# A change to a kernel

A Trainium2 kernel in raw Bass. Each change is traced through the code before it is run; then its result is given, and at the end why.

## The inputs

From the reference program:

~~~python
kernel_name = 'mk_adaln_d1_jaxref_r8_11a09c'
~~~

The reference program's inputs, by name, type and shape:

~~~text
L0_attn_x: float32 [8, 1024, 128]
L0_attn_mask: int32 [4, 256]
L0_attn_Wq: float32 [128, 128]
L0_attn_bq: float32 [128]
L0_attn_Wk: float32 [128, 128]
L0_attn_bk: float32 [128]
L0_attn_Wv: float32 [128, 128]
L0_attn_bv: float32 [128]
L0_attn_Wo: float32 [128, 128]
L0_attn_bo: float32 [128]
L0_ffn_gate_w: float32 [8, 128]
L0_ffn_lb_bias: float32 [8]
L0_ffn_expert_gate_w: float32 [8, 64, 128]
L0_ffn_expert_up_w: float32 [8, 64, 128]
L0_ffn_expert_down_w: float32 [8, 128, 64]
L0_ffn_shared_gate_w: float32 [128, 128]
L0_ffn_shared_up_w: float32 [128, 128]
L0_ffn_shared_down_w: float32 [128, 128]
L0_c: float32 [8, 128]
L0_wmod: float32 [128, 768]
~~~

## The kernel

This version passes the check below. Parts that the changes do not touch are left out, as marked.

~~~python
from contextlib import ExitStack
import concourse.bass as bass
from concourse import mybir
F32 = mybir.dt.float32
BF16 = mybir.dt.bfloat16
ALU = mybir.AluOpType
ACT = mybir.ActivationFunctionType
AX_X = mybir.AxisListType.X
ts = bass.ts
P = 128
CPB = 8
HEADS, HD = 16, 8
HV = HD + 1
FV = HEADS * HV
KVW = HEADS * HD * HV
THIRDS = [(0, 6), (6, 11), (11, 16)]
UNITS = 5
MASKED_OUT = -1.0e30
LN_EPS = 1e-5
def at(b, c, lag):
    while lag > c:
        b, c = b - 1, c + CPB
    return b, c - lag, b * CPB + (c - lag)
def adaln_block(nc, x_in, wq, bq, wk, bk, wv, bv, wo, bo, gate_w, lb_bias, eg_w, eu_w, ed_w,
                sg_w, su_w, sd_w, cond, wmod, out):
    B, S, D = x_in.shape
    E, I, _ = eg_w.shape
    NCH = B * S // P
    assert D == P and S == CPB * P and E * I == (UNITS - 1) * P and D == HEADS * HD
    XCH = NCH + 2
    TILES = B * 2
    with ExitStack() as ctx:
        def sb(name, shape, dt=F32):
            return ctx.enter_context(nc.sbuf_tensor(name, shape, dt))
        def bank(name):
            return ctx.enter_context(nc.psum_tensor(name, [P, 512], F32))
        def sem(name):
            return ctx.enter_context(nc.semaphore(name))
        x_all = sb("x_all", [P, XCH * P])
# ... lines 40 to 42 left out
        w_o_ga = sb("w_o_ga", [P, P])
# ... lines 44 to 47 left out
        modT = sb("modT", [P, 6, B])
        mod1 = sb("mod1", [P, 2])
        mod2 = sb("mod2", [P, 2])
# ... lines 51 to 64 left out
        ident = sb("ident", [P, P])
        ident_b = sb("ident_b", [P, P], BF16)
        tri = sb("tri", [P, P])
        head_mask = sb("head_mask", [P, FV])
        pick = sb("pick", [E, UNITS - 1, 2, I], BF16)
        ones_b = sb("ones_b", [P, P], BF16)
# ... lines 71 to 79 left out
        gabo_parts = sb("gabo_parts", [P, B * D], BF16)
# ... lines 81 to 87 left out
        rstd = sb("rstd", [P, 2, 4])
        nmr = sb("nmr", [P, 2, 4])
        xn = sb("xn", [P, 2, P])
        xn2 = sb("xn2", [P, 2, P])
        hT = sb("hT", [P, 2, P])
        h2T_w = sb("h2T_w", [P, CPB, P])
        e_qk = sb("e_qk", [P, 2, 2 * P])
        qk = sb("qk", [P, 4, 2 * P])
        v_aug = sb("v_aug", [P, 4, HEADS, HV])
        kv = sb("kv", [P, 2, KVW])
        qT = sb("qT", [P, 2, P])
        s_full = sb("s_full", [P, FV])
        s_bd = sb("s_bd", [P, 2, FV])
        prod = sb("prod", [P, KVW])
        red = sb("red", [P, FV])
        nd = sb("nd", [P, FV])
        den = sb("den", [P, HEADS])
        rec = sb("rec", [P, HEADS])
        val = sb("val", [P, 2, P])
        valT = sb("valT", [P, 2, P])
        logits = sb("logits", [P, NCH * E])
# ... lines 109 to 118 left out
        ps_t = bank("ps_t")
        ps_a = bank("ps_a")
        ps_q = bank("ps_q")
        ps_i = bank("ps_i")
        ps_s = bank("ps_s")
        ps_c = [bank(f"ps_c{k}") for k in range(3)]
# ... lines 125 to 140 left out
        h2T_stored = [sem("h2T_stored0"), sem("h2T_stored1")]
        def split_row(dve, part, row, rows, n, done, base):
            for k in range(3):
                src = row if k == 0 else rest
                nc.vector.tensor_copy(part(k), src[0:rows, 0:n]).then_inc(done, 1)
                dve.wait_ge(done, base + 2 * k + 1)
                if k < 2:
                    nc.vector.tensor_copy(hop[0:rows, 0:n], part(k)).then_inc(done, 1)
                    dve.wait_ge(done, base + 2 * k + 2)
                    nc.vector.tensor_tensor(rest[0:rows, 0:n], src[0:rows, 0:n], hop[0:rows, 0:n],
                                            ALU.subtract).then_inc(s["rest_done"], 1)
                    rest_count[0] += 1
                    dve.wait_ge(s["rest_done"], rest_count[0])
# ... lines 154 to 157 left out
        def pair_par(c):
            return ((c - 1) // 2 + 1) % 2 if c else 0
        def pair_cols(b, c):
            if isinstance(b, int):
                step_no = b * CPB + c
                return (0 if step_no + 2 < NCH else 2), (4 if step_no >= 6 else 2)
            return 0, 4
        def stat_before(pair):
            if isinstance(pair, int):
                return sum(2 if p < 4 or p > NCH // 2 else 4 for p in range(pair))
            return 4 * pair - 8
        def valid(n):
            return not isinstance(n, int) or 0 <= n < NCH
        def wait_count(eng, name, value, cap=None):
            if isinstance(value, int):
                if cap is not None:
                    value = min(value, cap)
                if value <= 0:
                    return
            eng.wait_ge(s[name], value)
        @block.sync
        def _(sp):
            def load(dst, src, done):
                sp.dma_start(dst, src).then_inc(done, 16)
            x_rows = x_in.rearrange("b (c p) d -> b p c d", p=P)
            out_rows = out.rearrange("b (t c p) d -> b t p c d", p=P, c=4)
            def x_batch(b):
                return x_all[:, ts(b, CPB * P)].rearrange("p (c d) -> p c d", d=D)
# ... lines 186 to 208 left out
            def store_h2T(b, half):
                _, _, last = at(b, 4 * half + 3, 0)
                sp.wait_ge(s["h2T_done"], last + 1)
                sp.dma_start(h2T_all[:, bass.ds(b * (CPB * P) + half * 512, 512)],
                             h2T_w[:, 4 * half:4 * half + 4, :]).then_inc(h2T_stored[half], 16)
# ... lines 214 to 228 left out
            def made(ins, wait=True):
                ins.then_inc(s["const_ident"], 1)
                n[0] += 1
                if wait:
                    pool.wait_ge(s["const_ident"], n[0])
# ... lines 234 to 272 left out
            def step(b, c):
                _, c2, n2 = at(b, c, 2)
                if not isinstance(n2, int) or 0 <= n2 < NCH:
                    pool.wait_ge(s["elu_done"], n2 + 1)
                    pool.wait_ge(s["v_done"], n2 + 1)
                    if not isinstance(n2, int) or n2 >= 2:
                        pool.wait_ge(s["C_done"], 3 * n2 - 3)
                    k_b = qk[:, c2 % 4, P:2 * P].rearrange("p (h d o) -> p h d o", h=HEADS, o=1)
                    v_b = v_aug[:, c2 % 4].rearrange("p h (o m) -> p h o m", o=1)
                    shape = [P, HEADS, HD, HV]
                    nc.gpsimd.tensor_tensor(kv[:, c2 % 2, :].rearrange("p (h d m) -> p h d m", h=HEADS, d=HD),
                                            k_b.broadcast_to(shape), v_b.broadcast_to(shape),
                                            ALU.mult).then_inc(s["kv_done"], 1)
                b3, c3, n = at(b, c, 3)
                if valid(n) and c3 < CPB - 1:
                    pool.wait_ge(s["s_read"], 7 * b3 + c3 + 1)
                    wait_count(pool, "inter_done", 7 * b3 + c3 - 1)
                    nc.gpsimd.tensor_tensor(s_bd[:, c3 % 2, :], s_full[:], head_mask[:], ALU.mult)\
                        .then_inc(s["sbd_done"], 1)
                if c % 2 == 0 and (not isinstance(b, int) or b * CPB + c <= NCH + 4):
                    lo, hi = pair_cols(b, c)
                    norm_factors(b * 4 + c // 2 + 1, (c // 2 + 1) % 2, lo, hi)
# ... lines 295 to 303 left out
        def _(pe):
            mm = nc.tensor.matmul
            pe.wait_ge(w_loaded, 160)
            pe.wait_ge(s["const_ident"], 2)
            nc.tensor.transpose(ps_t[:, 0:B], cond_sb[:], ident[0:B, 0:B]).then_inc(s["setup_pe"], 1)
            pe.wait_ge(s["setup_dve"], 3)
            for k in (0, 1, 3, 4):
# ... lines 311 to 319 left out
            def spread_g(k, banks, ready):
                for half in range(2):
                    for b in range(4):
                        last = mm(banks[half][:, ts(b, D)], spread[:, 4 * half + b, :], g8[:, ts(k, D)],
                                  start=True, stop=True)
                last.then_inc(ready, 1)
            def step(b, c):
                b3, c3, n = at(b, c, 3)
                def prefix(k):
                    if valid(n):
                        if k == 0:
                            pe.wait_ge(s["kv_done"], n + 1)
                        wait_count(pe, "qm_done", 3 * n - 2 + k)
                        h0, h1 = THIRDS[k]
                        w = HD * HV
                        mm(ps_c[k][:, 0:(h1 - h0) * w], tri[:], kv[:, c3 % 2, h0 * w:h1 * w],
                           start=True, stop=True).then_inc(s["C_done"], 1)
                prefix(0)
                b5, c5, m = at(b, c, 5)
                if valid(m):
                    pe.wait_ge(s["valT_done"], m + 1)
                    pe.wait_ge(s["woga_done"], b5 + 1)
                    wait_count(pe, "elu_done", m + 4, NCH)
                    wait_count(pe, "v_done", m + 4, NCH)
                    if not valid(m + 3):
                        pe.wait_ge(s["x1_done"], m)
                    mm(ps_a[:, 0:P], ones_b[:], gabo_parts[:, ts(b5, D)], start=True, stop=False)
                    mm(ps_a[:, 0:P], valT[:, c5 % 2, :], w_o_ga[:], start=False, stop=True).then_inc(s["y_done"], 1)
                prefix(1)
                _, c0, a = at(b, c, 0)
                if valid(a):
                    pe.wait_ge(s["xn_done"], a + 1)
                    wait_count(pe, "hT_done", a)
                    wait_count(pe, "h2T_done", a - 7)
                    wait_count(pe, "logits_done", a - 8)
                    nc.tensor.transpose(ps_t[:, 0:P], xn[:, c0 % 2, :], ident[:]).then_inc(s["xnT_done"], 1)
                prefix(2)
                if valid(n):
                    if c3 < CPB - 1:
                        wait_count(pe, "s_read", 7 * b3 + c3)
                        mm(ps_s[:, 0:FV], qk[:, c3 % 4, P:2 * P], v_aug[:, c3 % 4].rearrange("p h m -> p (h m)"),
                           start=(c3 == 0), stop=True, skip_group_check=True).then_inc(s["ktv_done"], 1)
                    if c3 > 0:
                        pe.wait_ge(s["qT_done"], n + 1)
                        pe.wait_ge(s["sbd_done"], 7 * b3 + c3)
                        wait_count(pe, "add_done", 7 * b3 + c3 - 1)
                        mm(ps_i[:, 0:FV], qT[:, c3 % 2, :], s_bd[:, (c3 - 1) % 2, :],
                           start=True, stop=True).then_inc(s["inter_done"], 1)
                _, c2, q = at(b, c, 2)
                if valid(q):
                    pe.wait_ge(s["elu_done"], q + 1)
                    wait_count(pe, "valT_done", q - 2)
                    wait_count(pe, "qT_done", q)
                    nc.tensor.transpose(ps_q[:, 0:P], qk[:, c2 % 4, 0:P], ident[:]).then_inc(s["qT_ps"], 1)
                _, c1, r = at(b, c, 1)
                if valid(r):
                    pe.wait_ge(s["hT_done"], r + 1)
                    wait_count(pe, "x1_done", r - 3)
                    wait_count(pe, "elu_done", r)
                    wait_count(pe, "v_done", r)
                    mm(ps_a[:, 0:3 * P], ones_b[:], bias_parts[:], start=True, stop=False)
                    mm(ps_a[:, 0:3 * P], hT[:, c1 % 2, :], w_qkv[:], start=False, stop=True)\
                        .then_inc(s["qkv_done"], 1)
                _, c4, v = at(b, c, 4)
                if valid(v):
                    pe.wait_ge(s["norm_done"], v + 1)
                    wait_count(pe, "qT_done", v + 3, NCH)
                    if not valid(v + 2):
                        pe.wait_ge(s["valT_done"], v)
                    nc.tensor.transpose(ps_q[:, 0:P], val[:, c4 % 2, :], ident[:]).then_inc(s["valT_ps"], 1)
                _, c8, l = at(b, c, 8)
                _, c7, u = at(b, c, 7)
                if valid(l):
                    pe.wait_ge(s["h2T_done"], l + 1)
                    wait_count(pe, "hT_done", l + 9, NCH)
                    wait_count(pe, "logits_done", l)
                    mm(ps_t[:, 256:256 + E], h2T_w[:, c8, :], rwT[:], start=True, stop=True)\
                        .then_inc(s["logits_ps"], 1)
                if valid(u):
                    pe.wait_ge(s["xn2_done"], u + 1)
                    wait_count(pe, "hT_done", u + 8, NCH)
                    wait_count(pe, "h2T_done", u)
                    nc.tensor.transpose(ps_t[:, 128:256], xn2[:, c7 % 2, :], ident[:]).then_inc(s["xn2T_ps"], 1)
# ... lines 403 to 405 left out
            pe.wait_ge(w2_loaded, 128)
            nc.tensor.transpose(ps_c[0][:, 0:E], raw_r[:], ident[0:E, 0:E]).then_inc(s["setup_pe"], 1)
            step(0, 1)
            step(0, 2)
# ... lines 410 to 417 left out
            for c in range(CPB):
                step(B, c)
            pe.wait_ge(s["qm_done"], 3 * NCH)
            pe.wait_ge(s["x1_done"], NCH)
            pe.wait_ge(s["add_done"], 7 * B)
            pe.wait_ge(s["sbd_done"], 7 * B)
            pe.wait_ge(w2_loaded, 128)
# ... lines 425 to 431 left out
            pe.wait_ge(s["gate_dve"], 21)
            mm(ps_a[:, 0:2 * E], ones_f[:], tot[:], start=True, stop=True).then_inc(s["gate_pe"], 1)
            def choice(b, first):
                pe.wait_ge(s["selw_done"], b + 1)
                if not first:
                    pe.wait_ge(s["selT_done"], b)
                sel_ps = ps_q[:].bitcast(BF16)
                for j in range(CPB):
                    last = nc.tensor.transpose(sel_ps[0:E, ts(j, P)], sel_w[:, ts(j, E)], ident_b[:])
                last.then_inc(s["selT_ps"], 1)
# ... lines 442 to 462 left out
            def down(b, i):
                t, u = divmod(i, UNITS)
                m = b * 10 + i
                pe.wait_ge(s["hid_done"], m + 1)
                if u == 0:
                    wait_count(pe, "ffn_done", 2 * b + t - 1)
                for j in range(4):
                    last = mm(ps_o[t][:, ts(j, P)], hid[:, i % 2, ts(j, P)], dwT[:, u, :],
                              start=(u == 0 and j == 0), stop=(u == UNITS - 1), skip_group_check=True)
                last.then_inc(s["down_done"], 1)
            def expert_row(b, last_row):
                for i in range(10):
                    if not (last_row and i == 9):
                        gate_up(b, i + 1)
                    down(b, i)
# ... lines 478 to 485 left out
        def _(act):
            A = nc.scalar.activation
# ... lines 488 to 494 left out
            act.wait_ge(s["setup_pe"], 3)
            A(g_raw[:], ps_q[0:B, 0:2 * D], ACT.Copy).then_inc(s["setup_act"], 1)
            act.wait_ge(s["setup_dve"], 4)
            def xn1(b, c):
                a_b, a_c, a = b, c, b * CPB + c
                if c == CPB:
                    a_b, a_c, a = b + 1, 0, (b + 1) * CPB
                if isinstance(a, int) and a >= NCH:
                    return
                pair = b * 4 + c // 2
                act.wait_ge(s["ln_done"], pair + 1)
                wait_count(act, "xnT_done", a - 1)
                par, col = (c // 2) % 2, c % 2
                A(xn[:, a_c % 2, :], x_all[:, ts(a, P)], ACT.Identity, bias=nmr[:, par, col:col + 1],
                  scale=rstd[:, par, col:col + 1]).then_inc(s["xn_done"], 1)
            def step(b, c):
                _, c0, a = at(b, c, 0)
                if valid(a):
                    if c == 0:
                        A(mod1[:], modT[:, 0:2, bass.ds(b, 1)].rearrange("p k o -> p (k o)"), ACT.Copy)\
                            .then_inc(s["mod1_done"], 1)
                        act.wait_ge(s["mod1_done"], b + 1)
                    act.wait_ge(s["xnT_done"], a + 1)
                    wait_count(act, "qkv_done", a - 1)
                    A(hT[:, c0 % 2, :], ps_t[:, 0:P], ACT.Identity, bias=mod1[:, 0:1],
                      scale=mod1[:, 1:2]).then_inc(s["hT_done"], 1)
                _, c7, u = at(b, c, 7)
                if valid(u):
                    j = c7 % 2
                    pair = b * 4 + (c - 1) // 2 + 1 if c else b * 4
                    act.wait_ge(s["ln_done"], pair + 1)
                    wait_count(act, "xn2T_ps", u - 1)
                    par = pair_par(c)
                    A(xn2[:, j, :], x_all[:, ts(u, P)], ACT.Identity, bias=nmr[:, par, 2 + j:3 + j],
                      scale=rstd[:, par, 2 + j:3 + j]).then_inc(s["xn2_done"], 1)
                _, c2, q = at(b, c, 2)
                b2 = b - 1 if c < 2 else b
                if valid(q):
                    act.wait_ge(s["qT_ps"], q + 1)
                    bq_, cq_, _ = at(b, c, 4)
                    wait_count(act, "inter_done", 7 * bq_ + cq_)
                    A(qT[:, c2 % 2, :], ps_q[:, 0:P], ACT.Copy).then_inc(s["qT_done"], 1)
                _, c1, r = at(b, c, 1)
                if valid(r):
                    act.wait_ge(s["qkv_done"], r + 1)
                    bk_, ck_, old = at(b, c, 5)
                    wait_count(act, "ktv_done", 7 * bk_ + min(ck_ + 1, 7))
                    wait_count(act, "kv_done", r - 3)
                    A(v_aug[:, c1 % 4, :, 0:HD], ps_a[:, 2 * P:3 * P].rearrange("p (h m) -> p h m", m=HD),
                      ACT.Copy).then_inc(s["v_done"], 1)
                    wait_count(act, "elu_done", r - 1)
                    A(e_qk[:, c1 % 2, :], ps_a[:, 0:2 * P], ACT.Exp, bias=neg1[:]).then_inc(s["exp_done"], 1)
                b3, c3, n = at(b, c, 3)
                if valid(n) and c3 < CPB - 1:
                    act.wait_ge(s["ktv_done"], 7 * b3 + c3 + 1)
                    wait_count(act, "sbd_done", 7 * b3 + c3)
                    A(s_full[:], ps_s[:, 0:FV], ACT.Copy).then_inc(s["s_read"], 1)
                _, c4, v = at(b, c, 4)
                if valid(v):
                    act.wait_ge(s["valT_ps"], v + 1)
                    wait_count(act, "y_done", v - 1)
                    A(valT[:, c4 % 2, :], ps_q[:, 0:P], ACT.Copy).then_inc(s["valT_done"], 1)
                _, c8, l = at(b, c, 8)
                if valid(l):
                    act.wait_ge(s["logits_ps"], l + 1)
                    if valid(u):
                        act.wait_ge(s["xn2T_ps"], u + 1)
                    A(logits[:, ts(l, E)], ps_t[:, 256:256 + E], ACT.Copy).then_inc(s["logits_done"], 1)
                if valid(u):
                    b7, _, _ = at(b, c, 7)
                    if c7 == 0:
                        A(mod2[:], modT[:, 3:5, bass.ds(b7, 1)].rearrange("p k o -> p (k o)"), ACT.Copy)\
                            .then_inc(s["mod2_done"], 1)
                        act.wait_ge(s["mod2_done"], b7 + 1)
                    act.wait_ge(s["xn2T_ps"], u + 1)
                    if not isinstance(b7, int) or b7 > 0:
                        act.wait_ge(h2T_stored[c7 // 4], b7 * 16)
                    A(h2T_w[:, c7, :], ps_t[:, 128:256], ACT.Identity, bias=mod2[:, 0:1],
                      scale=mod2[:, 1:2]).then_inc(s["h2T_done"], 1)
                xn1(b, c + 1)
            xn1(0, 0)
# ... lines 576 to 578 left out
            A(ga_bc[:, 512:1024], ps_s[:], ACT.Copy)
            A(rwT[:], ps_c[0][:, 0:E], ACT.Copy).then_inc(s["setup_act"], 1)
            for c in range(1, CPB):
                step(0, c)
# ... lines 583 to 587 left out
            act.wait_ge(s["gate_pe"], 1)
            A(gwT[:, 0:4, :].rearrange("p u d -> p (u d)"), ps_c[0][:], ACT.Copy).then_inc(s["gate_act"], 1)
            A(uwT[:, 0:4, :].rearrange("p u d -> p (u d)"), ps_c[1][:], ACT.Copy).then_inc(s["gate_act"], 1)
            A(dwT[:, 4, :], ps_i[:, 256:384], ACT.Copy)
            A(gwT[:, 4, :], ps_i[:, 0:128], ACT.Copy)
            A(uwT[:, 4, :], ps_i[:, 128:256], ACT.Copy).then_inc(s["gate_act"], 1)
            act.wait_ge(s["gate_dve"], 1)
            A(gl[1][:], gl[0][:], ACT.Exp, scale=-1.0).then_inc(s["gate_act"], 1)
# ... lines 596 to 599 left out
            def choice(b):
                act.wait_ge(s["selT_ps"], b + 1)
                A(selT[:, ts(b, CPB * P)], ps_q[0:E, :].bitcast(BF16), ACT.Copy).then_inc(s["selT_done"], 1)
            with act.Fori(0, B) as b:
                choice(b)
            def expert_row(b):
                for i in range(10):
                    m = b * 10 + i
                    masks = i + 1 - (i + 1) // UNITS
                    act.wait_ge(s["g_done"], b * 18 + i + 1 + masks)
                    wait_count(act, "hid_done", m - 1)
                    A(silu_g[:, i % 2, :], ps_g[i % 2][:], ACT.Silu).then_inc(s["silu_done"], 1)
# ... lines 612 to 615 left out
        def _(dve):
            V = nc.vector
# ... lines 618 to 620 left out
            V.memset(bias_parts[:], 0.0)
            V.memset(gabo_parts[:], 0.0).then_inc(s["dve_const"], 1)
            V.memset(minus_1[:], -1.0)
            V.memset(eps[:], LN_EPS)
            V.memset(half_m[:], -0.5).then_inc(s["dve_const"], 1)
            def statistics(lo, hi, chunks):
                for col in range(lo, hi):
                    V.bn_stats(st[:, col, :], x_all[:, ts(chunks[col], P)]).then_inc(s["stat_done"], 1)
            def mean_var(par, lo, hi):
                for col in range(lo, hi):
                    V.bn_aggr(agg[:, par, col, :], st[:, col, :]).then_inc(s["agg_done"], 1)
            def step(b, c):
                is_reg = not isinstance(b, int)
                no = b * CPB + c
                b3, c3, n = at(b, c, 3)
                if valid(n):
                    q = qk[:, c3 % 4, 0:P]
                    wait_count(dve, "red_done", n)
                    for k, (h0, h1) in enumerate(THIRDS):
                        dve.wait_ge(s["C_done"], 3 * n + k + 1)
                        rows = (h1 - h0) * HD
                        V.tensor_tensor(prod[:, h0 * HD * HV:h1 * HD * HV].rearrange("p (r m) -> p r m", m=HV),
                                        ps_c[k][:, 0:rows * HV].rearrange("p (r m) -> p r m", m=HV),
                                        q[:, h0 * HD:h1 * HD].rearrange("p (r o) -> p r o", o=1)
                                        .broadcast_to([P, rows, HV]), ALU.mult).then_inc(s["qm_done"], 1)
                b5, c5, m = at(b, c, 5)
                if valid(m):
                    dve.wait_ge(s["y_done"], m + 1)
                    V.tensor_tensor(x_all[:, ts(m, P)], ps_a[:, 0:P], x_all[:, ts(m, P)], ALU.add)\
                        .then_inc(s["x1_done"], 1)
                    if c5 == CPB - 1 and (is_reg or b < B):
                        V.tensor_tensor(w_o_ga[:], w_o[:], ga_bc[:, ts(b, D)], ALU.mult).then_inc(s["woga_done"], 1)
                pairs = c % 2 == 0 and (is_reg or no <= NCH + 4)
                if pairs:
                    lo, hi = pair_cols(b, c)
                    if hi == 4:
                        dve.wait_ge(s["x1_done"], no - 4)
                    pair = b * 4 + c // 2 + 1
                    dve.wait_ge(s["agg_done"], stat_before(pair))
                    statistics(lo, hi, [no + 2, no + 3, no - 6, no - 5])
                    dve.wait_ge(s["stat_done"], stat_before(pair) + hi - lo)
                    wait_count(dve, "ln_done", pair - 1)
                    if not valid(n):
                        mean_var((c // 2 + 1) % 2, lo, hi)
                if valid(n):
                    dve.wait_ge(s["qm_done"], 3 * n + 3)
                    V.tensor_reduce(red[:].rearrange("p (h m) -> p h m", m=HV),
                                    prod[:].rearrange("p (h d m) -> p h m d", d=HD, m=HV), AX_X, ALU.add)\
                        .then_inc(s["red_done"], 1)
                    if pairs:
                        mean_var((c // 2 + 1) % 2, lo, hi)
                _, c1, r = at(b, c, 1)
                if valid(r):
                    dve.wait_ge(s["exp_done"], r + 1)
                    bo_, co_, old = at(b, c, 5)
                    wait_count(dve, "kv_done", r - 3)
                    wait_count(dve, "ktv_done", 7 * bo_ + min(co_ + 1, 7))
                    wait_count(dve, "qT_ps", r - 3)
                    V.scalar_tensor_tensor(out=qk[:, c1 % 4, :], in0=e_qk[:, c1 % 2, :], scalar=1.0,
                                           in1=ps_a[:, 0:2 * P], op0=ALU.min, op1=ALU.max).then_inc(s["elu_done"], 1)
                if valid(n):
                    src = red
                    dve.wait_ge(s["red_done"], n + 1)
                    if c3 > 0:
                        dve.wait_ge(s["inter_done"], 7 * b3 + c3)
                        V.tensor_tensor(nd[:], ps_i[:, 0:FV], red[:], ALU.add).then_inc(s["add_done"], 1)
                        src = nd
                    if c3 > 0:
                        dve.wait_ge(s["add_done"], 7 * b3 + c3)
                    num = src[:].rearrange("p (h m) -> p h m", m=HV)
                    V.tensor_scalar(den[:], num[:, :, HD], 1e-6, None, ALU.add).then_inc(s["den_done"], 1)
                    dve.wait_ge(s["den_done"], n + 1)
                    V.reciprocal(rec[:], den[:]).then_inc(s["rec_done"], 1)
                    dve.wait_ge(s["rec_done"], n + 1)
                    wait_count(dve, "valT_ps", n - 1)
                    V.tensor_tensor(val[:, c3 % 2, :].rearrange("p (h m) -> p h m", m=HD), num[:, :, 0:HD],
                                    rec[:].rearrange("p (h o) -> p h o", o=1).broadcast_to([P, HEADS, HD]),
                                    ALU.mult).then_inc(s["norm_done"], 1)
# ... lines 699 to 702 left out
            dve.wait_ge(s["setup_act"], 1)
            V.tensor_scalar(condT[:, 0, :], condT[:, 0, :], 1.0, None, ALU.add).then_inc(s["setup_dve"], 1)
            dve.wait_ge(s["setup_dve"], 1)
            V.reciprocal(condT[:, 1, :], condT[:, 0, :]).then_inc(s["setup_dve"], 1)
            dve.wait_ge(s["setup_dve"], 2)
            V.tensor_tensor(condT[:, 2, :], ps_t[:, 0:B], condT[:, 1, :], ALU.mult).then_inc(s["setup_dve"], 1)
            dve.wait_ge(s["setup_act"], 2)
            V.tensor_scalar(modT[:, 1, :], modT[:, 1, :], 1.0, None, ALU.add)
# ... lines 711 to 733 left out
                    V.tensor_tensor(w_o_ga[:], w_o[:], ga_bc[:, 0:D], ALU.mult).then_inc(s["woga_done"], 1)
# ... lines 735 to 745 left out
            def link(ins):
                ins.then_inc(s["gate_dve"], 1)
                n[0] += 1
                dve.wait_ge(s["gate_dve"], n[0])
            def by_chunk(t):
                return t.rearrange("p (n e) -> p n e", e=E)
            def over_e(t):
                return t.rearrange("p (n o) -> p n o", o=1).broadcast_to([P, NCH, E])
# ... lines 754 to 783 left out
            def choice(b):
                wait_count(dve, "selT_ps", b)
                V.tensor_copy(sel_w[:], sel_m1[:, ts(b, CPB * E)]).then_inc(s["selw_done"], 1)
# ... lines 787 to 801 left out
            def finish(tile, b, t):
                dve.wait_ge(s["down_done"], UNITS * (tile + 1))
                wait_count(dve, "fin_done", tile)
                V.tensor_tensor(ffn[:].rearrange("p (j d) -> p j d", d=D),
                                ps_o[t][:].rearrange("p (j d) -> p j d", d=D),
                                gb_bc[:, ts(b, D)].rearrange("p (o d) -> p o d", o=1).broadcast_to([P, 4, D]),
                                ALU.mult).then_inc(s["ffn_done"], 1)
                dve.wait_ge(s["ffn_done"], tile + 1)
                xs = x_all[:, bass.ds(b * (CPB * P) + t * 512, 512)]
                V.tensor_tensor(xs, xs, ffn[:], ALU.add).then_inc(s["fin_done"], 1)
            def expert_row(b):
                for i in range(10):
                    m = b * 10 + i
                    dve.wait_ge(s["silu_done"], m + 1)
                    dve.wait_ge(s["u_done"], m + 1)
                    wait_count(dve, "down_done", m - 1)
                    V.tensor_tensor(hid[:, i % 2, :], silu_g[:, i % 2, :], ps_u[i % 2][:], ALU.mult)\
                        .then_inc(s["hid_done"], 1)
                    if i == 1 and (not isinstance(b, int) or b > 0):
                        finish(2 * b - 1, b - 1, 1)
                    if i == 6:
                        finish(2 * b, b, 0)
# ... lines 824 to 827 left out
_INS = ['L0_attn_x', 'L0_attn_Wq', 'L0_attn_bq', 'L0_attn_Wk', 'L0_attn_bk', 'L0_attn_Wv', 'L0_attn_bv',
# ... lines 829 to 831 left out
_OUTS = [((8, 1024, 128), 'float32')]
def kernel(**inputs):
# ... lines 834 to 839 left out
    for name in _INS:
        a = _np.ascontiguousarray(inputs[name])
        arrays[f"in_{name}_dram"] = a
        args.append(nc.dram_tensor(f"in_{name}_dram", a.shape, _mybir.dt.from_np(a.dtype), kind="ExternalInput").ap())
    for i, (shape, dtype) in enumerate(_OUTS):
        dt = _mybir.dt.from_np(_np.dtype(dtype))
        args.append(nc.dram_tensor(f"out_{i}_dram", shape, dt, kind="ExternalOutput").ap())
# ... lines 847 to 851 left out
~~~

## The check

Each version is built for the chip and then run in the instruction-level simulator with its race detector on. The run must end, and the outputs must be finite and agree with the reference within bounds. A version can fail by a data race, a semaphore race, a deadlock, NaN or inf, wrong values, a read of memory that it has not written, or a refusal by the build. The simulator fills memory that was never written with NaN and refuses most reads of bytes that still belong to an earlier tile. The race detector takes semaphore waits and drains, with what follows from them, as order. Queue order serves between TensorE's matmuls and transposes, except in the row-tile case below; on another engine it does not order a compute instruction's write after an earlier compute instruction's read, whatever the distance. It also counts as data races, when nothing orders them, two engines on one PSUM bank and 32-partition quadrant, reads included; two matmuls from different row tiles of one tiling mode into one bank and quadrant; and two Pool instructions in which different Q7 cores both read or both write the same 16 partitions, the cores being counted from each operand's start partition. A wait on an engine's compute instruction covers its earlier compute instructions. Most reads of SBUF or PSUM bytes last written under another tensor's name are refused, padding included.

## Change 1, to the kernel above

~~~diff
--- before.py
+++ after.py
@@ -324,82 +324,71 @@
                                   start=True, stop=True)
                 last.then_inc(ready, 1)
             def step(b, c):
-                b3, c3, n = at(b, c, 3)
-                def prefix(k):
-                    if valid(n):
-                        if k == 0:
-                            pe.wait_ge(s["kv_done"], n + 1)
-                        wait_count(pe, "qm_done", 3 * n - 2 + k)
-                        h0, h1 = THIRDS[k]
-                        w = HD * HV
-                        mm(ps_c[k][:, 0:(h1 - h0) * w], tri[:], kv[:, c3 % 2, h0 * w:h1 * w],
-                           start=True, stop=True).then_inc(s["C_done"], 1)
-                prefix(0)
-                b5, c5, m = at(b, c, 5)
-                if valid(m):
-                    pe.wait_ge(s["valT_done"], m + 1)
-                    pe.wait_ge(s["woga_done"], b5 + 1)
-                    wait_count(pe, "elu_done", m + 4, NCH)
-                    wait_count(pe, "v_done", m + 4, NCH)
-                    if not valid(m + 3):
-                        pe.wait_ge(s["x1_done"], m)
-                    mm(ps_a[:, 0:P], ones_b[:], gabo_parts[:, ts(b5, D)], start=True, stop=False)
-                    mm(ps_a[:, 0:P], valT[:, c5 % 2, :], w_o_ga[:], start=False, stop=True).then_inc(s["y_done"], 1)
-                prefix(1)
-                _, c0, a = at(b, c, 0)
-                if valid(a):
-                    pe.wait_ge(s["xn_done"], a + 1)
-                    wait_count(pe, "hT_done", a)
-                    wait_count(pe, "h2T_done", a - 7)
-                    wait_count(pe, "logits_done", a - 8)
-                    nc.tensor.transpose(ps_t[:, 0:P], xn[:, c0 % 2, :], ident[:]).then_inc(s["xnT_done"], 1)
-                prefix(2)
-                if valid(n):
-                    if c3 < CPB - 1:
-                        wait_count(pe, "s_read", 7 * b3 + c3)
-                        mm(ps_s[:, 0:FV], qk[:, c3 % 4, P:2 * P], v_aug[:, c3 % 4].rearrange("p h m -> p (h m)"),
-                           start=(c3 == 0), stop=True, skip_group_check=True).then_inc(s["ktv_done"], 1)
-                    if c3 > 0:
-                        pe.wait_ge(s["qT_done"], n + 1)
-                        pe.wait_ge(s["sbd_done"], 7 * b3 + c3)
-                        wait_count(pe, "add_done", 7 * b3 + c3 - 1)
-                        mm(ps_i[:, 0:FV], qT[:, c3 % 2, :], s_bd[:, (c3 - 1) % 2, :],
-                           start=True, stop=True).then_inc(s["inter_done"], 1)
-                _, c2, q = at(b, c, 2)
-                if valid(q):
-                    pe.wait_ge(s["elu_done"], q + 1)
-                    wait_count(pe, "valT_done", q - 2)
-                    wait_count(pe, "qT_done", q)
-                    nc.tensor.transpose(ps_q[:, 0:P], qk[:, c2 % 4, 0:P], ident[:]).then_inc(s["qT_ps"], 1)
                 _, c1, r = at(b, c, 1)
                 if valid(r):
                     pe.wait_ge(s["hT_done"], r + 1)
-                    wait_count(pe, "x1_done", r - 3)
                     wait_count(pe, "elu_done", r)
                     wait_count(pe, "v_done", r)
                     mm(ps_a[:, 0:3 * P], ones_b[:], bias_parts[:], start=True, stop=False)
                     mm(ps_a[:, 0:3 * P], hT[:, c1 % 2, :], w_qkv[:], start=False, stop=True)\
                         .then_inc(s["qkv_done"], 1)
+                _, c0, a = at(b, c, 0)
+                _, c8, u = at(b, c, 8)
+                if valid(u):
+                    pe.wait_ge(s["xn2_done"], u + 1)
+                    wait_count(pe, "hT_done", a, NCH)
+                    wait_count(pe, "logits_done", u)
+                    nc.tensor.transpose(ps_t[:, 128:256], xn2[:, c8 % 2, :], ident[:]).then_inc(s["xn2T_ps"], 1)
+                b3, c3, n = at(b, c, 3)
+                if valid(n):
+                    pe.wait_ge(s["kv_done"], n + 1)
+                    for k, (h0, h1) in enumerate(THIRDS):
+                        wait_count(pe, "qm_done", 3 * n - 2 + k)
+                        w = HD * HV
+                        mm(ps_c[k][:, 0:(h1 - h0) * w], tri[:], kv[:, c3 % 2, h0 * w:h1 * w],
+                           start=True, stop=True).then_inc(s["C_done"], 1)
+                    if c3 < CPB - 1:
+                        wait_count(pe, "s_read", 7 * b3 + c3)
+                        mm(ps_s[:, 0:FV], qk[:, c3 % 4, P:2 * P], v_aug[:, c3 % 4].rearrange("p h m -> p (h m)"),
+                           start=(c3 == 0), stop=True, skip_group_check=True).then_inc(s["ktv_done"], 1)
+                b5, c5, m = at(b, c, 5)
+                if valid(m) or valid(n):
+                    wait_count(pe, "x1_done", m)
+                    wait_count(pe, "add_done", 7 * b3 + max(c3 - 1, 0), 7 * B)
+                if valid(m):
+                    pe.wait_ge(s["valT_done"], m + 1)
+                    pe.wait_ge(s["woga_done"], b5 + 1)
+                    mm(ps_i[:, 256:384], ones_b[:], gabo_parts[:, ts(b5, D)], start=True, stop=False)
+                    mm(ps_i[:, 256:384], valT[:, c5 % 2, :], w_o_ga[:], start=False, stop=True)\
+                        .then_inc(s["y_done"], 1)
+                if valid(n) and c3 > 0:
+                    pe.wait_ge(s["qT_done"], n + 1)
+                    pe.wait_ge(s["sbd_done"], 7 * b3 + c3)
+                    mm(ps_i[:, 0:FV], qT[:, c3 % 2, :], s_bd[:, (c3 - 1) % 2, :],
+                       start=True, stop=True).then_inc(s["inter_done"], 1)
+                _, c2, q = at(b, c, 2)
                 _, c4, v = at(b, c, 4)
+                if valid(q):
+                    pe.wait_ge(s["elu_done"], q + 1)
+                if valid(q) or valid(v):
+                    wait_count(pe, "qT_done", q, NCH)
+                    wait_count(pe, "valT_done", v)
+                if valid(q):
+                    nc.tensor.transpose(ps_q[:, 0:P], qk[:, c2 % 4, 0:P], ident[:]).then_inc(s["qT_ps"], 1)
                 if valid(v):
                     pe.wait_ge(s["norm_done"], v + 1)
-                    wait_count(pe, "qT_done", v + 3, NCH)
-                    if not valid(v + 2):
-                        pe.wait_ge(s["valT_done"], v)
-                    nc.tensor.transpose(ps_q[:, 0:P], val[:, c4 % 2, :], ident[:]).then_inc(s["valT_ps"], 1)
-                _, c8, l = at(b, c, 8)
-                _, c7, u = at(b, c, 7)
-                if valid(l):
-                    pe.wait_ge(s["h2T_done"], l + 1)
-                    wait_count(pe, "hT_done", l + 9, NCH)
-                    wait_count(pe, "logits_done", l)
+                    nc.tensor.transpose(ps_q[:, P:2 * P], val[:, c4 % 2, :], ident[:]).then_inc(s["valT_ps"], 1)
+                if valid(a):
+                    pe.wait_ge(s["xn_done"], a + 1)
+                    wait_count(pe, "hT_done", a)
+                wait_count(pe, "logits_done", u)
+                if valid(u):
+                    pe.wait_ge(s["h2T_done"], u + 1)
+                if valid(a):
+                    nc.tensor.transpose(ps_t[:, 0:P], xn[:, c0 % 2, :], ident[:]).then_inc(s["xnT_done"], 1)
+                if valid(u):
                     mm(ps_t[:, 256:256 + E], h2T_w[:, c8, :], rwT[:], start=True, stop=True)\
                         .then_inc(s["logits_ps"], 1)
-                if valid(u):
-                    pe.wait_ge(s["xn2_done"], u + 1)
-                    wait_count(pe, "hT_done", u + 8, NCH)
-                    wait_count(pe, "h2T_done", u)
-                    nc.tensor.transpose(ps_t[:, 128:256], xn2[:, c7 % 2, :], ident[:]).then_inc(s["xn2T_ps"], 1)
             step(0, 0)
             pe.wait_ge(s["setup_dve"], 14)
             spread_g(0, (ps_i, ps_s), s["setup_pe"])
@@ -420,7 +409,7 @@
             pe.wait_ge(s["qm_done"], 3 * NCH)
             pe.wait_ge(s["x1_done"], NCH)
             pe.wait_ge(s["add_done"], 7 * B)
-            pe.wait_ge(s["sbd_done"], 7 * B)
+            pe.wait_ge(s["s_read"], 7 * B)
             pe.wait_ge(w2_loaded, 128)
             for bank_, shared, raw in ((ps_c[0], 0, raw_g), (ps_c[1], 1, raw_u), (ps_c[2], 2, raw_d)):
                 for u in range(UNITS):
@@ -508,70 +497,67 @@
                 A(xn[:, a_c % 2, :], x_all[:, ts(a, P)], ACT.Identity, bias=nmr[:, par, col:col + 1],
                   scale=rstd[:, par, col:col + 1]).then_inc(s["xn_done"], 1)
             def step(b, c):
-                _, c0, a = at(b, c, 0)
-                if valid(a):
-                    if c == 0:
-                        A(mod1[:], modT[:, 0:2, bass.ds(b, 1)].rearrange("p k o -> p (k o)"), ACT.Copy)\
-                            .then_inc(s["mod1_done"], 1)
-                        act.wait_ge(s["mod1_done"], b + 1)
-                    act.wait_ge(s["xnT_done"], a + 1)
-                    wait_count(act, "qkv_done", a - 1)
-                    A(hT[:, c0 % 2, :], ps_t[:, 0:P], ACT.Identity, bias=mod1[:, 0:1],
-                      scale=mod1[:, 1:2]).then_inc(s["hT_done"], 1)
-                _, c7, u = at(b, c, 7)
-                if valid(u):
-                    j = c7 % 2
-                    pair = b * 4 + (c - 1) // 2 + 1 if c else b * 4
-                    act.wait_ge(s["ln_done"], pair + 1)
-                    wait_count(act, "xn2T_ps", u - 1)
-                    par = pair_par(c)
-                    A(xn2[:, j, :], x_all[:, ts(u, P)], ACT.Identity, bias=nmr[:, par, 2 + j:3 + j],
-                      scale=rstd[:, par, 2 + j:3 + j]).then_inc(s["xn2_done"], 1)
-                _, c2, q = at(b, c, 2)
-                b2 = b - 1 if c < 2 else b
-                if valid(q):
-                    act.wait_ge(s["qT_ps"], q + 1)
-                    bq_, cq_, _ = at(b, c, 4)
-                    wait_count(act, "inter_done", 7 * bq_ + cq_)
-                    A(qT[:, c2 % 2, :], ps_q[:, 0:P], ACT.Copy).then_inc(s["qT_done"], 1)
                 _, c1, r = at(b, c, 1)
                 if valid(r):
                     act.wait_ge(s["qkv_done"], r + 1)
-                    bk_, ck_, old = at(b, c, 5)
+                    bk_, ck_, _ = at(b, c, 5)
                     wait_count(act, "ktv_done", 7 * bk_ + min(ck_ + 1, 7))
                     wait_count(act, "kv_done", r - 3)
                     A(v_aug[:, c1 % 4, :, 0:HD], ps_a[:, 2 * P:3 * P].rearrange("p (h m) -> p h m", m=HD),
                       ACT.Copy).then_inc(s["v_done"], 1)
                     wait_count(act, "elu_done", r - 1)
                     A(e_qk[:, c1 % 2, :], ps_a[:, 0:2 * P], ACT.Exp, bias=neg1[:]).then_inc(s["exp_done"], 1)
+                b8, c8, u = at(b, c, 8)
+                if valid(u):
+                    act.wait_ge(s["xn2T_ps"], u + 1)
+                    if c8 == 0:
+                        A(mod2[:], modT[:, 3:5, bass.ds(b8, 1)].rearrange("p k o -> p (k o)"), ACT.Copy)\
+                            .then_inc(s["mod2_done"], 1)
+                        act.wait_ge(s["mod2_done"], b8 + 1)
+                    if not isinstance(b8, int) or b8 > 0:
+                        act.wait_ge(h2T_stored[c8 // 4], b8 * 16)
+                    A(h2T_w[:, c8, :], ps_t[:, 128:256], ACT.Identity, bias=mod2[:, 0:1],
+                      scale=mod2[:, 1:2]).then_inc(s["h2T_done"], 1)
                 b3, c3, n = at(b, c, 3)
                 if valid(n) and c3 < CPB - 1:
                     act.wait_ge(s["ktv_done"], 7 * b3 + c3 + 1)
                     wait_count(act, "sbd_done", 7 * b3 + c3)
                     A(s_full[:], ps_s[:, 0:FV], ACT.Copy).then_inc(s["s_read"], 1)
-                _, c4, v = at(b, c, 4)
+                _, c2, q = at(b, c, 2)
+                b4, c4, v = at(b, c, 4)
                 if valid(v):
                     act.wait_ge(s["valT_ps"], v + 1)
+                if valid(q):
+                    act.wait_ge(s["qT_ps"], q + 1)
+                    wait_count(act, "inter_done", 7 * b4 + c4)
+                    A(qT[:, c2 % 2, :], ps_q[:, 0:P], ACT.Copy).then_inc(s["qT_done"], 1)
+                if valid(v):
                     wait_count(act, "y_done", v - 1)
-                    A(valT[:, c4 % 2, :], ps_q[:, 0:P], ACT.Copy).then_inc(s["valT_done"], 1)
-                _, c8, l = at(b, c, 8)
-                if valid(l):
-                    act.wait_ge(s["logits_ps"], l + 1)
-                    if valid(u):
-                        act.wait_ge(s["xn2T_ps"], u + 1)
-                    A(logits[:, ts(l, E)], ps_t[:, 256:256 + E], ACT.Copy).then_inc(s["logits_done"], 1)
+                    A(valT[:, c4 % 2, :], ps_q[:, P:2 * P], ACT.Copy).then_inc(s["valT_done"], 1)
+                _, c0, a = at(b, c, 0)
+                if valid(a) and c == 0:
+                    A(mod1[:], modT[:, 0:2, bass.ds(b, 1)].rearrange("p k o -> p (k o)"), ACT.Copy)\
+                        .then_inc(s["mod1_done"], 1)
+                    act.wait_ge(s["mod1_done"], b + 1)
                 if valid(u):
-                    b7, _, _ = at(b, c, 7)
-                    if c7 == 0:
-                        A(mod2[:], modT[:, 3:5, bass.ds(b7, 1)].rearrange("p k o -> p (k o)"), ACT.Copy)\
-                            .then_inc(s["mod2_done"], 1)
-                        act.wait_ge(s["mod2_done"], b7 + 1)
-                    act.wait_ge(s["xn2T_ps"], u + 1)
-                    if not isinstance(b7, int) or b7 > 0:
-                        act.wait_ge(h2T_stored[c7 // 4], b7 * 16)
-                    A(h2T_w[:, c7, :], ps_t[:, 128:256], ACT.Identity, bias=mod2[:, 0:1],
-                      scale=mod2[:, 1:2]).then_inc(s["h2T_done"], 1)
+                    act.wait_ge(s["logits_ps"], u + 1)
+                if valid(a):
+                    act.wait_ge(s["xnT_done"], a + 1)
+                    wait_count(act, "qkv_done", a - 1)
+                    A(hT[:, c0 % 2, :], ps_t[:, 0:P], ACT.Identity, bias=mod1[:, 0:1],
+                      scale=mod1[:, 1:2]).then_inc(s["hT_done"], 1)
+                if valid(u):
+                    A(logits[:, ts(u, E)], ps_t[:, 256:256 + E], ACT.Copy).then_inc(s["logits_done"], 1)
                 xn1(b, c + 1)
+                _, c7, w = at(b, c, 7)
+                if valid(w):
+                    j = c7 % 2
+                    pair = b * 4 + (c - 1) // 2 + 1 if c else b * 4
+                    act.wait_ge(s["ln_done"], pair + 1)
+                    wait_count(act, "xn2T_ps", w - 1)
+                    par = pair_par(c)
+                    A(xn2[:, j, :], x_all[:, ts(w, P)], ACT.Identity, bias=nmr[:, par, 2 + j:3 + j],
+                      scale=rstd[:, par, 2 + j:3 + j]).then_inc(s["xn2_done"], 1)
             xn1(0, 0)
             step(0, 0)
             act.wait_ge(s["setup_pe"], 5)
@@ -632,31 +618,60 @@
             def step(b, c):
                 is_reg = not isinstance(b, int)
                 no = b * CPB + c
+                _, c1, r = at(b, c, 1)
                 b3, c3, n = at(b, c, 3)
-                if valid(n):
-                    q = qk[:, c3 % 4, 0:P]
-                    wait_count(dve, "red_done", n)
-                    for k, (h0, h1) in enumerate(THIRDS):
+                b4, c4, v = at(b, c, 4)
+                b5, c5, m = at(b, c, 5)
+                if valid(r):
+                    dve.wait_ge(s["exp_done"], r + 1)
+                    wait_count(dve, "kv_done", r - 3)
+                    wait_count(dve, "ktv_done", 7 * b5 + min(c5 + 1, 7))
+                    wait_count(dve, "qT_ps", r - 3)
+                    V.scalar_tensor_tensor(out=qk[:, c1 % 4, :], in0=e_qk[:, c1 % 2, :], scalar=1.0,
+                                           in1=ps_a[:, 0:2 * P], op0=ALU.min, op1=ALU.max).then_inc(s["elu_done"], 1)
+                def times_q(k):
+                    if valid(n):
+                        h0, h1 = THIRDS[k]
+                        rows = (h1 - h0) * HD
                         dve.wait_ge(s["C_done"], 3 * n + k + 1)
-                        rows = (h1 - h0) * HD
                         V.tensor_tensor(prod[:, h0 * HD * HV:h1 * HD * HV].rearrange("p (r m) -> p r m", m=HV),
                                         ps_c[k][:, 0:rows * HV].rearrange("p (r m) -> p r m", m=HV),
-                                        q[:, h0 * HD:h1 * HD].rearrange("p (r o) -> p r o", o=1)
+                                        qk[:, c3 % 4, h0 * HD:h1 * HD].rearrange("p (r o) -> p r o", o=1)
                                         .broadcast_to([P, rows, HV]), ALU.mult).then_inc(s["qm_done"], 1)
-                b5, c5, m = at(b, c, 5)
+                num = (nd if c4 > 0 else red)[:].rearrange("p (h m) -> p h m", m=HV)
+                wait_count(dve, "red_done", min(n, NCH) if isinstance(n, int) else n)
+                times_q(0)
+                if valid(v):
+                    wait_count(dve, "add_done", 7 * b4 + c4)
+                    wait_count(dve, "rec_done", v)
+                    V.tensor_scalar(den[:], num[:, :, HD], 1e-6, None, ALU.add).then_inc(s["den_done"], 1)
+                times_q(1)
+                if valid(v):
+                    dve.wait_ge(s["den_done"], v + 1)
+                    wait_count(dve, "norm_done", v)
+                    V.reciprocal(rec[:], den[:]).then_inc(s["rec_done"], 1)
+                times_q(2)
                 if valid(m):
                     dve.wait_ge(s["y_done"], m + 1)
-                    V.tensor_tensor(x_all[:, ts(m, P)], ps_a[:, 0:P], x_all[:, ts(m, P)], ALU.add)\
+                    if valid(n) and c3 > 0:
+                        dve.wait_ge(s["inter_done"], 7 * b3 + c3)
+                    V.tensor_tensor(x_all[:, ts(m, P)], ps_i[:, 256:384], x_all[:, ts(m, P)], ALU.add)\
                         .then_inc(s["x1_done"], 1)
                     if c5 == CPB - 1 and (is_reg or b < B):
                         V.tensor_tensor(w_o_ga[:], w_o[:], ga_bc[:, ts(b, D)], ALU.mult).then_inc(s["woga_done"], 1)
+                if valid(v):
+                    dve.wait_ge(s["rec_done"], v + 1)
+                    wait_count(dve, "valT_ps", v - 1)
+                    V.tensor_tensor(val[:, c4 % 2, :].rearrange("p (h m) -> p h m", m=HD), num[:, :, 0:HD],
+                                    rec[:].rearrange("p (h o) -> p h o", o=1).broadcast_to([P, HEADS, HD]),
+                                    ALU.mult).then_inc(s["norm_done"], 1)
                 pairs = c % 2 == 0 and (is_reg or no <= NCH + 4)
                 if pairs:
                     lo, hi = pair_cols(b, c)
+                    pair = b * 4 + c // 2 + 1
+                    dve.wait_ge(s["agg_done"], stat_before(pair))
                     if hi == 4:
                         dve.wait_ge(s["x1_done"], no - 4)
-                    pair = b * 4 + c // 2 + 1
-                    dve.wait_ge(s["agg_done"], stat_before(pair))
                     statistics(lo, hi, [no + 2, no + 3, no - 6, no - 5])
                     dve.wait_ge(s["stat_done"], stat_before(pair) + hi - lo)
                     wait_count(dve, "ln_done", pair - 1)
@@ -664,38 +679,16 @@
                         mean_var((c // 2 + 1) % 2, lo, hi)
                 if valid(n):
                     dve.wait_ge(s["qm_done"], 3 * n + 3)
+                    wait_count(dve, "norm_done", n)
                     V.tensor_reduce(red[:].rearrange("p (h m) -> p h m", m=HV),
                                     prod[:].rearrange("p (h d m) -> p h m d", d=HD, m=HV), AX_X, ALU.add)\
                         .then_inc(s["red_done"], 1)
                     if pairs:
                         mean_var((c // 2 + 1) % 2, lo, hi)
-                _, c1, r = at(b, c, 1)
-                if valid(r):
-                    dve.wait_ge(s["exp_done"], r + 1)
-                    bo_, co_, old = at(b, c, 5)
-                    wait_count(dve, "kv_done", r - 3)
-                    wait_count(dve, "ktv_done", 7 * bo_ + min(co_ + 1, 7))
-                    wait_count(dve, "qT_ps", r - 3)
-                    V.scalar_tensor_tensor(out=qk[:, c1 % 4, :], in0=e_qk[:, c1 % 2, :], scalar=1.0,
-                                           in1=ps_a[:, 0:2 * P], op0=ALU.min, op1=ALU.max).then_inc(s["elu_done"], 1)
-                if valid(n):
-                    src = red
-                    dve.wait_ge(s["red_done"], n + 1)
                     if c3 > 0:
+                        dve.wait_ge(s["red_done"], n + 1)
                         dve.wait_ge(s["inter_done"], 7 * b3 + c3)
                         V.tensor_tensor(nd[:], ps_i[:, 0:FV], red[:], ALU.add).then_inc(s["add_done"], 1)
-                        src = nd
-                    if c3 > 0:
-                        dve.wait_ge(s["add_done"], 7 * b3 + c3)
-                    num = src[:].rearrange("p (h m) -> p h m", m=HV)
-                    V.tensor_scalar(den[:], num[:, :, HD], 1e-6, None, ALU.add).then_inc(s["den_done"], 1)
-                    dve.wait_ge(s["den_done"], n + 1)
-                    V.reciprocal(rec[:], den[:]).then_inc(s["rec_done"], 1)
-                    dve.wait_ge(s["rec_done"], n + 1)
-                    wait_count(dve, "valT_ps", n - 1)
-                    V.tensor_tensor(val[:, c3 % 2, :].rearrange("p (h m) -> p h m", m=HD), num[:, :, 0:HD],
-                                    rec[:].rearrange("p (h o) -> p h o", o=1).broadcast_to([P, HEADS, HD]),
-                                    ALU.mult).then_inc(s["norm_done"], 1)
             dve.wait_ge(x_loaded[0], 16)
             statistics(0, 2, [0, 1])
             dve.wait_ge(s["stat_done"], 2)
~~~

### Trace

1. Hunks in order.
   - PE `step`: new order is qkv, xn2T, C, ktv, y, inter, qT, valT, xnT, logits. y moves from `ps_a` to `ps_i[:, 256:384]`, valT to `ps_q[:, P:2*P]`, and xn2T goes from lag 7 to lag 8.
   - PE tail: `sbd_done` becomes `s_read`, 7*B.
   - ACT `step`: reordered. h2T goes to lag 8, the xn2 write stays at lag 7 but comes last, and valT reads the new columns.
   - DVE `step`, first part: elu first, products interleaved with den/rec of lag 4, x1 reads `ps_i`, norm at lag 4.
   - DVE `step`, second part: reduce gains `norm_done`; the add into `nd` ends the step; the old elu and normalisation are removed.

2. `ps_a`. In `step` only qkv writes it now. Before `mm(ps_a[:, 0:3 * P]` PE waits for `hT_done` r+1, `elu_done` r and `v_done` r. The dropped `x1_done` r-3 guarded the y read, which has left this bank. ACT reads v, then exp; DVE elu waits for `exp_done` r+1, which covers v as well, so the two readers never meet. At no=1, r=0 the zero waits vanish and nothing had read the bank in the loop.

3. `ps_i`, the riskiest new sharing: y in 256:384, inter in 0:144, DVE reading both. Can PE write while DVE reads? Before y, PE waits `x1_done` m and `add_done` 7*b3+max(c3-1,0). At no=5: m=0, n=2, c3=2, so the add wait is 1, and n=1 gave add 1. At c3=1 the wait is 7*b3, and c3=0 makes no add. At c3=0 it is again 7*b3, the c3=7 add of the earlier batch. In the tail, no=NCH+4 gives c3=1, b3=B, capped at 7B. All prior reads are therefore complete.

4. In the other direction, DVE x1 reads y while PE may be writing inter in the same step. `if valid(n) and c3 > 0: dve.wait_ge(s["inter_done"], 7 * b3 + c3)` closes that. With c3=0 there is no inter, and the next y waits for that x1. The add waits for the same inter count. Written bits: y opens with `start=True` and accumulates immediately in PE order; inter then opens with its own start. The Trainium skill's PSUM page says a start clears bits, not data, so y's finished sum survives and no open group is cut.

5. First use of `ps_i`: `spread_g` fills it in setup. The first loop write is inter at no=4, behind `sbd_done` 1, hence ACT's `s_read`, which comes after `A(ga_bc[:, 512:1024], ps_s[:]`. Lines 576 to 578 are left out; the first loop use of the bank is still no=4, as y starts at no=5.

6. `ps_q`. PE writes qT columns, then valT columns, after `qT_done` q (cap NCH) and `valT_done` v. ACT waits for `valT_ps` v+1 before reading qT, so its first read follows both writes. With q invalid (no=NCH+2) the cap gives NCH and v=NCH-2 is still handled. Does the moved norm make a cycle? valT needs `norm_done` v+1 in this very step. DVE reaches norm through exp, C_done, y_done and inter_done, all earlier in PE and ACT order in this step, plus `valT_ps` v-1 from before. ACT stops at `valT_ps` only after exp, h2T and s_read are issued. No cycle.

7. `ps_t`. xn2T of u=no-8 waits `hT_done` a (cap NCH) and `logits_done` u, so ACT's last reads are over. ACT reads h2T after `xn2T_ps`; PE then waits `h2T_done` u+1 before xnT and logits. ACT waits `logits_ps` u+1 and `xnT_done` a+1 before reading either. At no=8: u=0, a=8. At no=NCH+7: u=NCH-1, a invalid, and h2T/logits waits carry the order. When u is negative, `hT_done` a alone orders consecutive xnT writes.

8. xn2 pipeline. ACT writes slot (no-7)%2 at the end of step no; PE reads it at no+1 as c8%2, the same slot. Overwrite waits `xn2T_ps` w-1, the transpose of w-2. At no=7: w=0, pair=4, computed at no=6 with parity 0; `pair_par(7)` gives (3+1)%2=0. `norm_factors` is left out in part. A rewrite at even step E+4 must follow xn2 of chunk E-5 at E+2: DVE's statistics wait `x1_done` E, that x1 needs y at PE step E+4, and PE's xn2T of E-5 lies at step E+3 behind `xn2_done`. The aggregates come after that, so what is computed from them is ordered. In the early steps with hi=2 no xn2 exists yet; PE's qkv 3 behind `hT_done` 4 precedes the C that the step-4 aggregation awaits.

9. ACT self-hazards, where the queue gives no write-after-read order. `mod2` at c8=0: the preceding h2T must have finished; the wait on `xn2T_ps` u+1 follows PE's earlier logits, which waited `h2T_done`. `mod1` at c=0: `qkv_done` r+1 was awaited at the top, and qkv waited `hT_done` r+1=a. `h2T_w` reuse waits `h2T_stored[c8 // 4]` at b8*16; logits of the old contents were awaited too. All three hold.

10. DVE normalisation. At step no, v=n-1. `red_done` min(n, NCH)=v+1 covers both the first-chunk source `red` and the reuse of `prod`. `add_done` 7*b4+c4 covers `nd`. `den` rewrite: `rec_done` v; `rec` rewrite: `norm_done` v; `val` rewrite: `valT_ps` v-1. Then reduce rewrites `red` after `norm_done` n, that is norm of v, and after `add_done` for v. `nd` is rewritten after the same norm. At no=3, n=0: all skip. At NCH+3: n=NCH, v=NCH-1, cap holds.

11. elu moved first. The slot's old q part was last read by products of n=r-4, whose `qm_done` DVE awaited two steps earlier; PE's transpose by `qT_ps` r-3; Pool by `kv_done` r-3; ktv by 7*b5+min(c5+1,7). `e_qk` is protected by `elu_done` r-1 on ACT. `qT` reuse: inter of lag 4, count 7*b4+c4. `valT` reuse: `y_done` v-1. These are the right counts.

12. Other PE inputs: y awaits `valT_done` m+1, written one step earlier, and `woga_done` b5+1. DVE rewrites `w_o_ga` at c5=7 after `y_done` m+1, so PE had finished reading. x1 overwrites x_all chunk m after its statistics, whose `stat_done` was awaited. `s_bd[0]` at c3=0 awaits only inter 7*b3-1, but also `s_read`, which follows a ktv issued after inter c3=7; PE completes in order.

13. Tail: `s_read` 7*B is ACT's last read of `ps_s` in `step`. `sbd_done` ordered Pool's SBUF read, which PE's PSUM writes do not touch. `x1_done` NCH and `add_done` 7*B empty `ps_i`; y's wait on `valT_done` empties `ps_q`. ACT's last h2T and logits fall at step NCH+7, and PE's printed last loop runs to c=7, enough for lag 8.

14. Operands: `ps_i[:, 256:384]` lies within one 2 KiB bank, x1 has one PSUM input, and the new reads are all of columns PE writes first. Register-valued waits at b=1 are not negative (`logits_done` 0, `xn2T_ps` 0).

15. Weighing: no fault found. The riskiest access is the shared `ps_i`, closed by the `inter_done` wait before x1 and the `x1_done`/`add_done` pair before y. The remaining doubt lies in the left-out parts of `norm_factors` and the step loops. Forecast: the version should pass.

Verdict before the run: it passes the check (chance of passing: 85 in 100).

### Result

The version passed the check.

## Why change 1 passed

A near version deadlocked:

~~~text
DeadlockException: Deadlock detected!
simulate(): machine quiescent with 7 timeline(s) still parked — deadlock:
  Core 0: PE waits for DVE, DVE waits for PE.
  The program has branches, so an instruction said to be still to come may never run.
  Core 0: PE is stuck at I-646 (Matmult, kernel.py:365): norm_done (Sem138) is 1 and must be >= 2. DVE I-2717 (TensorTensor, kernel.py:665) would add 1, but comes 2 instructions after I-2714, where DVE is stuck; 14 more instructions would add to it.
[cut]
~~~

From that version to this one:

~~~diff
--- before.py
+++ after.py
@@ -352,16 +352,4 @@
                         mm(ps_s[:, 0:FV], qk[:, c3 % 4, P:2 * P], v_aug[:, c3 % 4].rearrange("p h m -> p (h m)"),
                            start=(c3 == 0), stop=True, skip_group_check=True).then_inc(s["ktv_done"], 1)
-                _, c2, q = at(b, c, 2)
-                _, c4, v = at(b, c, 4)
-                if valid(q):
-                    pe.wait_ge(s["elu_done"], q + 1)
-                if valid(q) or valid(v):
-                    wait_count(pe, "qT_done", q, NCH)
-                    wait_count(pe, "valT_done", v)
-                if valid(q):
-                    nc.tensor.transpose(ps_q[:, 0:P], qk[:, c2 % 4, 0:P], ident[:]).then_inc(s["qT_ps"], 1)
-                if valid(v):
-                    pe.wait_ge(s["norm_done"], v + 1)
-                    nc.tensor.transpose(ps_q[:, P:2 * P], val[:, c4 % 2, :], ident[:]).then_inc(s["valT_ps"], 1)
                 b5, c5, m = at(b, c, 5)
                 if valid(m) or valid(n):
@@ -379,4 +367,16 @@
                     mm(ps_i[:, 0:FV], qT[:, c3 % 2, :], s_bd[:, (c3 - 1) % 2, :],
                        start=True, stop=True).then_inc(s["inter_done"], 1)
+                _, c2, q = at(b, c, 2)
+                _, c4, v = at(b, c, 4)
+                if valid(q):
+                    pe.wait_ge(s["elu_done"], q + 1)
+                if valid(q) or valid(v):
+                    wait_count(pe, "qT_done", q, NCH)
+                    wait_count(pe, "valT_done", v)
+                if valid(q):
+                    nc.tensor.transpose(ps_q[:, 0:P], qk[:, c2 % 4, 0:P], ident[:]).then_inc(s["qT_ps"], 1)
+                if valid(v):
+                    pe.wait_ge(s["norm_done"], v + 1)
+                    nc.tensor.transpose(ps_q[:, P:2 * P], val[:, c4 % 2, :], ident[:]).then_inc(s["valT_ps"], 1)
                 if valid(a):
                     pe.wait_ge(s["xn_done"], a + 1)
~~~

The riskiest point is the order of PE's `step`. DVE reaches the `norm_done` increment for chunk v only after its x1 block, which begins `dve.wait_ge(s["y_done"], m + 1)` and may also wait for `inter_done`. PE's `pe.wait_ge(s["norm_done"], v + 1)` must therefore come after the matmuls that raise `y_done` and `inter_done`. This version issues both first.

The near version put the `ps_q` transposes ahead of them. At step 4, v=0 and m is invalid, so DVE reaches norm without y and `norm_done` becomes 1. At step 5, v=1 and m=0: PE waits for `norm_done` 2 before issuing y, while DVE waits for `y_done` 1 before norm. The message shows exactly "norm_done (Sem138) is 1 and must be >= 2" at PE's I-646, with DVE stuck at I-2714 ahead of the norm at I-2717. I-2714 likely belongs to the x1 block; the printed part of the message does not name its instruction or its wait. The rule is read from the code: each in-order queue waits for an increment standing later in the other.

The shared `ps_i` holds too: x1 waits for this step's inter, and y waits for `x1_done` m and for the earlier `add_done` count.

On a chip. No chip run of this version is shown, and a pass in the simulator leaves that open.

The trace in hindsight. The forecast was right. Step 6 decided it: it asks whether the moved norm makes a cycle and closes it because `y_done` and `inter_done` stand "all earlier in PE and ACT order in this step". The near version's deadlock is that cycle with the order reversed.

Steps 3 and 4 give sound counts for `ps_i`: at step 5 the add wait is 1, and the tail cap is 7B.



Step 5 leans on left-out lines for the readers of the setup contents of `ps_i`, and step 8 on the partly omitted `norm_factors`. Step 14's first register trip, b=1, also rests on a loop not printed. The pass settles these under the checker only.

To carry over. When blocks are reordered on one engine's queue, check for each wait that the other engine's increment does not itself stand behind a wait for something this queue issues later. Test the first trip on which all the blocks in the possible cycle are valid, here step 5 for y, inter, valT and norm.
